# A change to a kernel

A Trainium2 kernel in raw Bass. Each change is traced through the code before it is run; then its result is given, and at the end why.

## The inputs

From the reference program:

~~~python
kernel_name = 'mk_adj_resnorm_d4_adj_r2_2f38fe'
~~~

The reference program's inputs, by name, type and shape:

~~~text
x: float32 [4096, 128]
adj: float32 [4096, 4096]
L0_gnn_W_msg: float32 [128, 128]
L0_gnn_b_msg: float32 [128]
L0_gnn_W_ih: float32 [384, 128]
L0_gnn_W_hh: float32 [384, 128]
L0_gnn_b_ih: float32 [384]
L0_gnn_b_hh: float32 [384]
L1_gnn_weight: float32 [128, 128]
L1_gnn_bias: float32 [128]
L2_gnn_Wq: float32 [128, 128]
L2_gnn_bq: float32 [128]
L2_gnn_Wk: float32 [128, 128]
L2_gnn_bk: float32 [128]
L2_gnn_Wv: float32 [128, 128]
L2_gnn_bv: float32 [128]
L2_gnn_Ws: float32 [128, 128]
L2_gnn_bs: float32 [128]
L2_gnn_Wb: float32 [384, 1]
L3_gnn_weight: float32 [128, 128]
L3_gnn_bias: float32 [128]
~~~

## The kernel

This version passes the check below. Parts that the changes do not touch are left out, as marked.

~~~python
from contextlib import ExitStack
import concourse.bass as bass
from concourse import mybir
F32 = mybir.dt.float32
F32R = mybir.dt.float32r
BF16 = mybir.dt.bfloat16
ALU = mybir.AluOpType
ACT = mybir.ActivationFunctionType
AX = mybir.AxisListType
P = 128
N = 4096
CONSTS = 6
WEIGHTS = 19
TILES = N // P
CHUNK = 512
CHUNKS = N // CHUNK
TPC = CHUNK // P
SLOTS = 8
JPS = TILES // SLOTS
H, C = 4, 32
BLOCK = 1024
BLOCKS = N // BLOCK
COLS = TPC * BLOCKS
UPB = BLOCK // P
SCORE_SCALE = 1.0 / float(C) ** 0.5
# ... lines 26 to 67 left out
    def bank(self, use):
        return self.BANKS[self.uses.index(use) % len(self.BANKS)]
# ... lines 70 to 81 left out
TURN_BANKS = TurnBanks()
# ... lines 83 to 85 left out
def build_program(nc, adj_cols, adj, x_tiles, x_t, w_msg, b_msg, w_ih, w_hh, b_ih, b_hh, w_gcn, b_gcn,
                  w_q, b_q, w_k, b_k, w_vs, b_vs, w_beta, w_hyp, b_hyp, out):
    x1_dram = nc.dram_tensor("x1_dram", [P, TILES * P], F32)
    x2_dram = nc.dram_tensor("x2_dram", [P, TILES * P], F32)
# ... lines 90 to 93 left out
    with ExitStack() as ctx:
        def sb(name, shape, dt=F32):
            return ctx.enter_context(nc.sbuf_tensor(name, shape, dt))
        def sem(name):
            return ctx.enter_context(nc.semaphore(name))
        k4 = sb("k4", [P, H, N], F32R)
        parts = sb("parts", [P, 2, CHUNK], F32R)
        stat_x = sb("stat_x", [P, TILES, P])
        stat_s = sb("stat_s", [P, TILES, P])
        arena = sb("arena", [P, 25600])
        ident = sb("ident", [P, P])
        early = sb("early", [P, 8 * P])
        wgcn, wq, wk, bgcn = [early[:, i * P:(i + 1) * P] for i in range(4)]
        wvs, bvs = early[:, 4 * P:6 * P], early[:, 6 * P:8 * P]
# ... lines 108 to 116 left out
        bmsg, bih, bhh, bq, bk = cut(1), cut(3), cut(3), cut(1), cut(1)
# ... lines 118 to 130 left out
        rowmax, rowsum, noedge, rrow = cut(4), cut(4), cut(4), cut(4)
        mix = cut(16)
# ... lines 133 to 137 left out
        RING = SLOTS * JPS * CHUNK
        ring = arena[:, 0:RING].rearrange("p (s j i) -> p s j i", s=SLOTS, j=JPS)
        stages = [arena[:, RING + i * CHUNK:RING + (i + 1) * CHUNK] for i in range(18)]
        agg_t, msg_t, xt_in, r_t, z_t, n_t, hn_t, y_t, x_new, x_new_t = stages[:10]
        colsum = arena[:, RING + 10 * CHUNK:RING + 12 * CHUNK]
        wih = arena[:, RING + 12 * CHUNK:RING + 12 * CHUNK + 384]
# ... lines 144 to 149 stand in the diff
        turned = arena[:, at:at + 4 * CHUNK].rearrange("p (s n) -> p s n", s=4)
        at += 4 * CHUNK
        adj_in = arena[:, at:at + 2 * BLOCK].rearrange("p (s n) -> p s n", s=2)
        at += 2 * BLOCK
        maskbias = [half_[:, i * BLOCK:(i + 1) * BLOCK] for half_ in
                    (arena[:, at:at + BLOCK].bitcast(BF16), early[:, :].bitcast(BF16)) for i in range(2)]
        at += BLOCK
        o_t, wide, o_n, root_g, x2_g, y_g, x3_g, mx_g = [arena[:, at + i * CHUNK:at + (i + 1) * CHUNK]
                                                        for i in range(8)]
        x3_t = wide
        bank = ctx.enter_context(nc.psum_tensor("bank", [P, 8, CHUNK], F32))
        def tiles(ap):
            return ap.rearrange("p (t f) -> p t f", f=P)
        def per_tile(row, n=TPC):
            return row.unsqueeze(1).to_broadcast([P, n, P])
        x_in = sem("x_in")
        weights_in = sem("weights_in")
        consts_set = sem("consts_set")
        bias_dve = sem("bias_dve")
        bias_act = sem("bias_act")
        bias_pool = sem("bias_pool")
        ring_landed = [sem(f"ring_landed{s}") for s in range(SLOTS)]
        ring_multiplied = sem("ring_multiplied")
        ring_summed = sem("ring_summed")
        half_summed = sem("half_summed")
        gru_pe, gru_act, gru_dve, gru_pool = [sem(f"gru_{e}") for e in ("pe", "act", "dve", "pool")]
        gru_xt_in, gru_x1_out = sem("gru_xt_in"), sem("gru_x1_out")
        GP = Steps("degree", "msg", "r", "z", "n_in", "n_hid", "y_turned", "x1_turned", "support")
        GA = Steps("agg", "msg", "r", "z", "n", "x1_t")
        GV = Steps("degree", "deg_on", "hn", "rhn", "npre", "diff", "zdiff", "nz", "y", "bn6", "bn", "x1", "dinv", "scaled")
        GG = Steps("deg_max", "deg_pow", "eps", "rstd")
        gcn_pe, gcn_act, gcn_dve, gcn_pool = [sem(f"gcn_{e}") for e in ("pe", "act", "dve", "pool")]
        gcn_x1_in, gcn_x2_out, gcn_root_out = sem("gcn_x1_in"), sem("gcn_x2_out"), sem("gcn_root_out")
        gcn_k_out, gcn_q_out, gcn_k4_in = sem("gcn_k_out"), sem("gcn_q_out"), sem("gcn_k4_in")
        CP = Steps("turned", "x2_turned", "k", "q", "vs")
        CA = Steps("agg", "x2_t", "k_hi", "q_hi")
        CV = Steps("self", "dinv", "y", "bn6", "bn", "x2", "k_lo", "q_lo", "v", "root")
        CG = Steps("x1_bias", "eps", "rstd")
        adj_landed = [sem(f"adj_landed{s}") for s in range(2)]
        q4_landed = [sem(f"q4_landed{s}") for s in range(2)]
        bias_ready = sem("bias_ready")
        scores_ready = sem("scores_ready")
        masked_ready = sem("masked_ready")
        shift_ready = sem("shift_ready")
        exp_ready = sem("exp_ready")
        unit_turned = sem("unit_turned")
# ... lines 196 to 202 stand in the diff
        TG = Steps("wsum", "pair", "rowsum", "noedge", "guard", "recip", "mix")
        att_pe, att_act, att_dve, att_pool = [sem(f"att_{e}") for e in ("pe", "act", "dve", "pool")]
        att_in, att_x3_out = sem("att_in"), sem("att_x3_out")
        AP_ = Steps("x3_turned", "mx")
        AA = Steps("ez", "x3_t", "mx", "ln_a", "ln_b", "tanh", "ln_c", "ln_d")
# ... lines 208 to 213 left out
        hyp_pe, hyp_act, hyp_dve, hyp_pool = [sem(f"hyp_{e}") for e in ("pe", "act", "dve", "pool")]
        hyp_in, hyp_out, hyp_sub = sem("hyp_in"), sem("hyp_out"), sem("hyp_sub")
        HP = Steps("turned")
# ... lines 217 to 221 left out
        def _(sp):
            def load_ring(layer, c, first):
                for s in range(SLOTS):
                    turn = layer * CHUNKS + c
                    if not first:
                        sp.wait_ge(ring_multiplied, (turn - 1) * SLOTS + s + 1)
                        if layer == 0 or is_zero(c):
                            sp.wait_ge(ring_summed, (turn - 1) * SLOTS + s + 1)
# ... lines 230 to 246 left out
            def load_queries(c, t, fresh):
                if not (fresh and t < 2):
                    sp.wait_ge(scores_ready, (c * TPC + t - 1) * BLOCKS * H)
# ... lines 250 to 262 left out
            def load_residuals(c):
# ... lines 264 to 266 left out
                sp.dma_start(x2_g, x2_dram[:, bass.ds(c * CHUNK, CHUNK)]).then_inc(att_in, 16)
                sp.dma_start(root_g, root_dram[:, bass.ds(c * CHUNK, CHUNK)]).then_inc(att_in, 16)
            def store_x3(c):
                sp.wait_ge(att_dve, AV(c, "x3"))
                sp.dma_start(x3_dram[:, bass.ds(c * CHUNK, CHUNK)], x3_g).then_inc(att_x3_out, 16)
            sp.wait_ge(ring_multiplied, 2 * CHUNKS * SLOTS)
            sp.wait_ge(gcn_dve, CV(CHUNKS - 1, "root"))
            sp.wait_ge(gcn_q_out, 64 * CHUNKS)
            sp.wait_ge(gcn_k4_in, 64 * CHUNKS)
            sp.wait_ge(gcn_root_out, 16 * CHUNKS)
            sp.wait_ge(gcn_x2_out, 16 * CHUNKS)
# ... lines 278 to 295 left out
        def _(pe):
            def turn4(dst_bank, src):
                for t in range(4):
                    last = pe.transpose(bank[:, dst_bank, t * P:(t + 1) * P], src[:, t * P:(t + 1) * P], ident[:, :])
                return last
# ... lines 301 to 311 left out
            def degree(c):
                pe.wait_ge(ring_summed, (c + 1) * SLOTS)
                for t in range(TPC):
                    for half_ in range(2):
                        last = pe.matmul(bank[:, 7, t:t + 1], colsum[:, half_ * CHUNK + t * P:half_ * CHUNK + (t + 1) * P],
                                         ones, start=(half_ == 0), stop=(half_ == 1))
                last.then_inc(gru_pe, 1)
            def message(c):
                pe.wait_ge(gru_act, GA(c, "agg"))
                pe.matmul(bank[:, 2, :], wmsg, agg_t, start=True, stop=True).then_inc(gru_pe, 1)
            def gates(c):
                pe.wait_ge(gru_act, GA(c, "msg"))
                pe.wait_ge(gru_xt_in, 16 * (c + 1))
                for g in range(2):
                    pe.matmul(bank[:, 3 + g, :], wih[:, g * P:(g + 1) * P], msg_t, start=True, stop=False)
                    pe.matmul(bank[:, 3 + g, :], whh[:, g * P:(g + 1) * P], xt_in, start=False,
                              stop=True).then_inc(gru_pe, 1)
                pe.matmul(bank[:, 5, :], wih[:, 2 * P:3 * P], msg_t, start=True, stop=True).then_inc(gru_pe, 1)
                pe.matmul(bank[:, 6, :], whh[:, 2 * P:3 * P], xt_in, start=True, stop=True).then_inc(gru_pe, 1)
            def turn_y(c):
                pe.wait_ge(gru_dve, GV(c, "y"))
                turn4(7, y_t).then_inc(gru_pe, 1)
            def turn_x1(c):
                pe.wait_ge(gru_dve, GV(c, "x1"))
                turn4(7, x_new).then_inc(gru_pe, 1)
            def support(c):
                pe.wait_ge(gru_act, GA(c, "x1_t"))
                for t in range(TPC):
                    last = pe.matmul(bank[:, 1, t * P:(t + 1) * P], x_new_t[:, t * P:(t + 1) * P], wgcn[:, :],
# ... lines 341 to 361 stand in the diff
            def run(hooks):
                for s in sorted(hooks):
                    for hook in hooks[s]:
                        hook()
            pe.wait_ge(x_in, 16)
            product(0, 0, {})
            pe.wait_ge(weights_in, 16 * WEIGHTS)
            pe.wait_ge(consts_set, CONSTS)
            with pe.Fori(1, CHUNKS) as c:
                pe.wait_ge(gru_act, GA(c - 1, "agg"))
# ... lines 372 to 379 stand in the diff
                product(1, c, gcn_hooks(c - 1))
            run(gcn_hooks(CHUNKS - 1))
            def scores(c, m, h, fresh):
                t, b = m // BLOCKS, m % BLOCKS
                if b == 0 and h == 0:
                    pe.wait_ge(q4_landed[t % 2], 64 * (2 * c + t // 2 + 1))
                if not (fresh and m == 0 and h < 2):
                    pe.wait_ge(masked_ready, (c * COLS + m) * H + h - 1)
                u = 2 * (h % 2)
                for i in range(BLOCK // CHUNK):
                    at_ = b * BLOCK + i * CHUNK
                    last = pe.matmul(bank[:, u + i, :], parts[:, t % 2, h * P:(h + 1) * P],
                                     k4[:, h, at_:at_ + CHUNK], start=True, stop=True)
                last.then_inc(scores_ready, 1)
            def turn_bank(c, first, use):
                prev, chunks = TURN_BANKS.before(use, first)
                if prev is None:
                    return
                if prev[0] == "unit":
                    k = prev[1] * UPB + prev[2]
                    if prev[2] in VECTOR_UNITS:
                        pe.wait_ge(unit_copied_dve, (c - chunks) * len(BY_VECTOR) + BY_VECTOR.index(k) + 1)
# ... lines 402 to 408 stand in the diff
                if u == 0:
                    pe.wait_ge(exp_ready, (c * COLS + n) * H + H)
                turn_bank(c, first, ("unit", n, u))
                b_ = TURN_BANKS.bank(("unit", n, u))
                for h in range(H):
                    last = pe.transpose(bank[:, b_, h * P:(h + 1) * P], cols[:, n % 4, h, u * P:(u + 1) * P],
                                        ident[:, :])
                last.then_inc(unit_turned, 1)
            def attend(c, k, first):
# ... lines 418 to 424 stand in the diff
                    pe.wait_ge(unit_copied_act, c * len(BY_SCALAR) + BY_SCALAR.index(k) + 1)
                for h in range(H):
                    last = pe.matmul(bank[h * C:(h + 1) * C, 7, b * P:(b + 1) * P],
                                     stat_x[:, b * UPB + u, h * C:(h + 1) * C], turned[:, k % 4, h * P:(h + 1) * P],
# ... lines 429 to 437 stand in the diff
                    turn_bank(body_c, False, ("x3",))
                turn4(dst, x3_g).then_inc(att_pe, 1)
            def mobius_product(c, dst, body_c=None):
                pe.wait_ge(att_act, AA(c, "x3_t"))
                if body_c is not None:
                    turn_bank(body_c, False, ("mx",))
                for t in range(TPC):
                    last = pe.matmul(bank[:, dst, t * P:(t + 1) * P], x3_t[:, t * P:(t + 1) * P], whyp[:, :],
                                     start=True, stop=True)
                last.then_inc(att_pe, 1)
            def attention(c, first, last_chunk):
                for n in range(COLS):
                    for u in range(UPB):
# ... lines 451 to 462 left out
                        if (n, u) == X3_AT and not first:
                            turn_x3(c - 1, TURN_BANKS.bank(("x3",)), c)
                        if (n, u) == MX_AT and not first:
                            mobius_product(c - 1, TURN_BANKS.bank(("mx",)), c)
# ... lines 467 to 469 left out
            pe.wait_ge(gcn_dve, CV(CHUNKS - 1, "root"))
            for i in range(SCORE_LEAD):
                scores(0, i // H, i % H, True)
# ... lines 473 to 475 left out
            attention(CHUNKS - 1, False, True)
            def turn_u(c):
                pe.wait_ge(hyp_act, HA(c, "agg"))
                turn4(1, agg_t).then_inc(hyp_pe, 1)
# ... lines 480 to 487 stand in the diff
                pe.wait_ge(hyp_act, HA(c - 1, "agg"))
                product(2, c, {0: [lambda: turn_u(c - 1)]})
            turn_u(last)
        @block.scalar
        def _(act):
            for ap, src in ((wmsg, w_msg), (wih, w_ih), (whh, w_hh), (bmsg, b_msg), (bih, b_ih), (bhh, b_hh),
                            (bq, b_q), (bk, b_k), (wgcn[:, :], w_gcn), (wq[:, :], w_q), (wk[:, :], w_k),
                            (wvs[:, :], w_vs), (whyp[:, :], w_hyp)):
# ... lines 496 to 505 left out
            def gru(c, first):
                if not first:
                    act.wait_ge(gru_dve, GV(c - 1, "y"))
                    act.wait_ge(gru_x1_out, 16 * c)
                act.dma_start(xt_in, x_t[:, bass.ds(c * CHUNK, CHUNK)]).then_inc(gru_xt_in, 16)
                act.wait_ge(ring_multiplied, (c + 1) * SLOTS)
                act.activation(agg_t, bank[:, 0, :], ACT.Copy).then_inc(gru_act, 1)
                act.wait_ge(gru_pe, GP(c, "msg"))
                act.activation(msg_t, bank[:, 2, :], ACT.Relu, bias=bmsg).then_inc(gru_act, 1)
                act.wait_ge(gru_pe, GP(c, "r"))
                act.activation(r_t, bank[:, 3, :], ACT.Tanh, bias=brz[:, 0:1], scale=0.5).then_inc(gru_act, 1)
                act.wait_ge(gru_pe, GP(c, "z"))
                act.activation(z_t, bank[:, 4, :], ACT.Tanh, bias=brz[:, 1:2], scale=0.5).then_inc(gru_act, 1)
                act.wait_ge(gru_dve, GV(c, "npre"))
                act.activation(n_t, hn_t, ACT.Tanh, bias=bih[:, 2:3]).then_inc(gru_act, 1)
                act.wait_ge(gru_dve, GV(c, "x1"))
                act.dma_start(x1_dram[:, bass.ds(c * CHUNK, CHUNK)], x_new).then_inc(gru_x1_out, 16)
                act.wait_ge(gru_pe, GP(c, "x1_turned"))
                act.activation(x_new_t, bank[:, 7, :], ACT.Copy).then_inc(gru_act, 1)
            gru(0, True)
            with act.Fori(1, CHUNKS) as c:
                gru(c, False)
            def gcn(c, first):
                if not first:
                    act.wait_ge(gcn_dve, CV(c - 1, "y"))
                else:
# ... lines 532 to 564 stand in the diff
                    act.wait_ge(shift_ready, c * COLS + m + 1)
                piece = cols[:, m % 4, h, :]
                i = b * H + h
                act.activation(piece, piece, ACT.Exp, bias=shift[:, t % 2, i:i + 1], scale=SCORE_SCALE,
                               accum_out=blocksum[:, t % 2, i:i + 1]).then_inc(exp_ready, 1)
            def copy_unit(c, n, u, first):
                k = n * UPB + u
                act.wait_ge(unit_turned, c * COLS * UPB + k + 1)
                if not (first and k < 4):
                    act.wait_ge(unit_used, c * COLS * UPB + k - 3)
                act.activation(turned[:, k % 4, :], bank[:, TURN_BANKS.bank(("unit", n, u)), :],
# ... lines 576 to 596 stand in the diff
                    act.activation(mx_g, bank[:, mx_bank, :], ACT.Copy).then_inc(att_act, 1)
                def logs(name):
                    act.wait_ge(att_pool, AG(c, name))
                    act.activation(t1, s3, ACT.Ln, bias=1.0, scale=1.0).then_inc(att_act, 1)
                    act.activation(t2, s3, ACT.Ln, bias=1.0, scale=-1.0).then_inc(att_act, 1)
# ... lines 602 to 606 left out
            def attention(c, first, last_chunk):
                post = {} if first else post_steps(c - 1, TURN_BANKS.bank(("x3",)), TURN_BANKS.bank(("mx",)), c * TPC)
                for n in range(COLS):
                    for u in range(UPB):
                        if n % BLOCKS == BLOCKS - 1 and u == 4:
                            block_weights(c, n // BLOCKS)
                        if n % BLOCKS == 0 and u == 2:
# ... lines 614 to 635 left out
            def hyperbolic(c, first):
# ... lines 637 to 640 left out
                act.dma_start(res_in, x3_dram[:, bass.ds(c * CHUNK, CHUNK)]).then_inc(hyp_in, 16)
                act.wait_ge(ring_multiplied, (2 * CHUNKS + c + 1) * SLOTS)
                act.activation(agg_t, bank[:, 0, :], ACT.Copy).then_inc(hyp_act, 1)
                act.wait_ge(hyp_pe, HP(c, "turned"))
                for t in range(TPC):
                    last = act.activation(y_t[:, t * P:(t + 1) * P], bank[:, 1, t * P:(t + 1) * P], ACT.Square,
                                          accum_out=s1[:, t:t + 1])
                last.then_inc(hyp_act, 1)
# ... lines 649 to 651 left out
                act.activation(t2, s3, ACT.Ln, bias=1.0, scale=1.0).then_inc(hyp_act, 1)
                act.activation(t3, s3, ACT.Ln, bias=1.0, scale=-1.0).then_inc(hyp_act, 1)
                act.wait_ge(hyp_pool, HG(c, "fac"))
                for t in range(TPC):
                    last = act.activation(msg_t[:, t * P:(t + 1) * P], bank[:, 1, t * P:(t + 1) * P], ACT.Relu,
                                          scale=s5[:, t:t + 1])
                last.then_inc(hyp_act, 1)
                act.wait_ge(hyp_act, HA(c, "w"))
                for t in range(TPC):
                    last = act.activation(y_t[:, t * P:(t + 1) * P], msg_t[:, t * P:(t + 1) * P], ACT.Square,
                                          accum_out=s6[:, t:t + 1])
                last.then_inc(hyp_act, 1)
# ... lines 664 to 666 left out
                act.dma_start(out[:, bass.ds(c * CHUNK, CHUNK)], x_new).then_inc(hyp_out, 16)
# ... lines 668 to 671 left out
        def _(dve):
            def row_stats(src, sem_):
                for t in range(TPC):
                    last = dve.bn_stats(bn6[:, 6 * t:6 * t + 6], src[:, t * P:(t + 1) * P])
                last.then_inc(sem_, 1)
            def mean_and_var(sem_, st, c):
                dve.wait_ge(sem_, st(c, "bn6"))
                dve.nop(nofuse=True)
                for t in range(TPC):
                    last = dve.bn_aggr(mean_var[:, t, :], bn6[:, 6 * t:6 * t + 6])
                last.then_inc(sem_, 1)
# ... lines 683 to 685 left out
            def normalise(dst, src):
                for t in range(TPC):
                    last = dve.tensor_scalar(dst[:, t * P:(t + 1) * P], src[:, t * P:(t + 1) * P],
                                             mean_var[:, t, 0:1], rstd[:, t:t + 1], ALU.subtract, ALU.mult)
                return last
            dve.wait_ge(weights_in, 16 * WEIGHTS)
            dve.tensor_tensor(wbo[:, :], wbo[:, :], wb3, ALU.add).then_inc(bias_dve, 1)
            dve.tensor_tensor(wbr[:, :], wbr[:, :], wb3, ALU.subtract).then_inc(bias_dve, 1)
            dve.tensor_tensor(brz, bih[:, 0:2], bhh[:, 0:2], ALU.add).then_inc(bias_dve, 1)
# ... lines 695 to 701 left out
            def sum_slot(c, s, fresh):
# ... lines 703 to 705 left out
                if s == 0:
                    if not fresh:
                        dve.wait_ge(gru_pe, GP(c - 1, "degree"))
                    dve.tensor_tensor(colsum, lo, hi, ALU.add).then_inc(ring_summed, 1)
                else:
                    dve.wait_ge(ring_summed, c * SLOTS + s)
                    dve.tensor_tensor(colsum, colsum, lo, ALU.add).then_inc(half_summed, 1)
                    dve.wait_ge(half_summed, c * (SLOTS - 1) + s)
                    dve.tensor_tensor(colsum, colsum, hi, ALU.add).then_inc(ring_summed, 1)
            def gru_steps(c):
                def degree():
                    dve.wait_ge(gru_pe, GP(c, "degree"))
                    dve.tensor_scalar(deg, bank[:, 7, 0:4], 1.0, None, ALU.add).then_inc(gru_dve, 1)
                    dve.wait_ge(gru_dve, GV(c, "degree"))
                    dve.tensor_scalar(deg_on, deg, 0.0, None, ALU.is_gt).then_inc(gru_dve, 1)
                def gate():
                    dve.wait_ge(gru_pe, GP(c, "n_hid"))
                    dve.tensor_scalar(hn_t, bank[:, 6, :], bhh[:, 2:3], 0.5, ALU.add, ALU.mult).then_inc(gru_dve, 1)
                    dve.wait_ge(gru_dve, GV(c, "hn"))
                    dve.wait_ge(gru_act, GA(c, "r"))
                    dve.scalar_tensor_tensor(hn_t, r_t, 1.0, hn_t, ALU.add, ALU.mult).then_inc(gru_dve, 1)
                    dve.wait_ge(gru_dve, GV(c, "rhn"))
                    dve.tensor_tensor(hn_t, bank[:, 5, :], hn_t, ALU.add).then_inc(gru_dve, 1)
                def blend():
                    dve.wait_ge(gru_act, GA(c, "n"))
                    dve.tensor_tensor(y_t, xt_in, n_t, ALU.subtract).then_inc(gru_dve, 1)
                    dve.wait_ge(gru_dve, GV(c, "diff"))
                    dve.scalar_tensor_tensor(y_t, z_t, 1.0, y_t, ALU.add, ALU.mult).then_inc(gru_dve, 1)
                    dve.wait_ge(gru_dve, GV(c, "zdiff"))
                    dve.scalar_tensor_tensor(y_t, y_t, 0.5, n_t, ALU.mult, ALU.add).then_inc(gru_dve, 1)
                    dve.wait_ge(gru_dve, GV(c, "nz"))
                    dve.tensor_tensor(y_t, y_t, xt_in, ALU.add).then_inc(gru_dve, 1)
# ... lines 738 to 740 left out
                def norm():
                    dve.wait_ge(gru_pool, GG(c, "rstd"))
                    normalise(x_new, bank[:, 7, :]).then_inc(gru_dve, 1)
                def scale():
                    dve.wait_ge(gru_pool, GG(c, "deg_pow"))
                    dcol = dinv[:, bass.ds(c * TPC, TPC)]
                    dve.tensor_tensor(dcol, deg, deg_on, ALU.mult).then_inc(gru_dve, 1)
                    dve.wait_ge(gru_dve, GV(c, "dinv"))
                    dve.wait_ge(gru_pe, GP(c, "support"))
                    dve.tensor_tensor(stat_s[:, bass.ds(c * TPC, TPC), :], tiles(bank[:, 1, :]),
                                      dcol.unsqueeze(2).to_broadcast([P, TPC, P]), ALU.mult).then_inc(gru_dve, 1)
                return {0: [degree], 2: [gate, blend], 4: [stats], 5: [norm], 7: [scale]}
            def sums(c, fresh, steps):
                for s in range(SLOTS):
# ... lines 755 to 759 left out
                sums(c, False, gru_steps(c - 1))
            last_steps = gru_steps(CHUNKS - 1)
            for s in sorted(last_steps):
                for step in last_steps[s]:
# ... lines 764 to 770 stand in the diff
                dve.wait_ge(gcn_pool, CG(c, "x1_bias"))
                for t in range(TPC):
                    s_ = slice(t * P, (t + 1) * P)
                    last = dve.scalar_tensor_tensor(y_n[:, s_], y_n[:, s_], deg[:, t:t + 1], res_in[:, s_],
                                                    ALU.mult, ALU.add)
                last.then_inc(gcn_dve, 1)
                dve.wait_ge(gcn_dve, CV(c, "y"))
                norm_stats(y_n, gcn_dve, CV, c)
# ... lines 779 to 790 stand in the diff
                for k, dst in ((0, stat_x[:, bass.ds(c * TPC, TPC), :]), (1, tiles(root_out))):
                    if k == 1 and not is_zero(c):
                        dve.wait_ge(gcn_root_out, 16 * c)
                    dve.tensor_tensor(dst, both[:, :, k, :], per_tile(bvs[:, k * P:(k + 1) * P]),
                                      ALU.add).then_inc(gcn_dve, 1)
# ... lines 796 to 798 left out
            def mask(c, m, h, first):
                t, b = m // BLOCKS, m % BLOCKS
# ... lines 801 to 804 left out
                dve.wait_ge(scores_ready, (c * COLS + m) * H + h + 1)
                dve.nop(nofuse=True)
                i = b * H + h
                dve.tensor_tensor_reduce(out=cols[:, m % 4, h, :],
                                         in0=bank[:, 2 * (h % 2):2 * (h % 2) + 2, :].rearrange("p b n -> p (b n)"),
                                         in1=maskbias[m % 4], scale=1.0, scalar=LOWEST, op0=ALU.add,
                                         op1=ALU.max, accum_out=blockmax[:, t % 2, i:i + 1]).then_inc(masked_ready, 1)
                if h == H - 1:
                    dve.wait_ge(masked_ready, (c * COLS + m) * H + H)
                    dve.tensor_scalar(shift[:, t % 2, b * H:(b + 1) * H], blockmax[:, t % 2, b * H:(b + 1) * H],
                                      -SCORE_SCALE, None, ALU.mult).then_inc(shift_ready, 1)
            def copy_unit(c, n, u, first):
                k = n * UPB + u
                dve.wait_ge(unit_turned, c * COLS * UPB + k + 1)
                if not (first and k < 4):
                    dve.wait_ge(unit_used, c * COLS * UPB + k - 3)
                dve.tensor_copy(turned[:, k % 4, :], bank[:, TURN_BANKS.bank(("unit", n, u)), :]).then_inc(unit_copied_dve, 1)
            def below_max(c, t):
# ... lines 823 to 844 stand in the diff
                    dve.tensor_reduce(zz, tiles(y_g), AX.X, ALU.add).then_inc(att_dve, 1)
                def gate():
                    dve.wait_ge(att_act, AA(c, "ez"))
                    dve.tensor_scalar(ez, ez, 1.0, None, ALU.add).then_inc(att_dve, 1)
# ... lines 849 to 853 left out
                def norm():
                    dve.wait_ge(att_pool, AG(c, "rstd"))
                    normalise(x3_g, y_g).then_inc(att_dve, 1)
                def norm_x3():
                    dve.wait_ge(att_pool, AG(c, "x3sq"))
                    dve.tensor_reduce(xx, tiles(y_g), AX.X, ALU.add).then_inc(att_dve, 1)
                def norm_mx():
                    dve.wait_ge(att_pool, AG(c, "mxsq"))
                    dve.tensor_reduce(mm, tiles(y_g), AX.X, ALU.add).then_inc(att_dve, 1)
                def bias_mx():
                    dve.wait_ge(att_pool, AG(c, "mxhb"))
                    dve.tensor_reduce(mh, tiles(root_g), AX.X, ALU.add).then_inc(att_dve, 1)
                def norm_h():
                    dve.wait_ge(att_pool, AG(c, "hsq"))
                    dve.tensor_reduce(hh, tiles(y_g), AX.X, ALU.add).then_inc(att_dve, 1)
# ... lines 869 to 891 left out
            dve.wait_ge(ring_multiplied, 2 * CHUNKS * SLOTS)
# ... lines 893 to 904 left out
            def hyperbolic(c):
                dve.wait_ge(hyp_pool, HG(c, "fh"))
                dve.tensor_tensor(y_n, msg_t, res_in, ALU.add).then_inc(hyp_dve, 1)
# ... lines 908 to 912 left out
                normalise(x_new, y_n).then_inc(hyp_dve, 1)
# ... lines 914 to 917 left out
        def _(pool):
# ... lines 919 to 932 left out
            def stage(sem_, st):
                def step(c, name, ins):
                    ins.then_inc(sem_, 1)
                    pool.wait_ge(sem_, st(c, name))
                    pool.nop(nofuse=True)
                return step
            def rsqrt_var(c, step):
                pool.nop(nofuse=True)
                step(c, "eps", pool.tensor_scalar(rstd, mean_var[:, :, 1], LN_EPS, None, ALU.add))
                step(c, "rstd", pool.tensor_tensor(rstd, rstd, minus_half, ALU.pow))
            def gru(c):
                step = stage(gru_pool, GG)
                pool.wait_ge(gru_dve, GV(c, "deg_on"))
# ... lines 946 to 948 left out
                pool.wait_ge(gru_dve, GV(c, "bn"))
# ... lines 950 to 952 left out
                gru(c)
            def gcn(c):
                step = stage(gcn_pool, CG)
                pool.wait_ge(gcn_x1_in, 16 * (c + 1))
# ... lines 957 to 962 stand in the diff
                                   k4_dram[bass.ds(c, 1), g, :, :, :].rearrange("o h c n -> (o c) h n")
                                   ).then_inc(gcn_k4_in, 16)
# ... lines 965 to 970 stand in the diff
                    pool.wait_ge(masked_ready, (c * COLS + m - 3) * H)
                pool.nop(nofuse=True)
                pool.tensor_scalar(maskbias[m % 4], adj_in[:, m % 2, :], 0.0, MASKED, ALU.is_equal,
                                   ALU.mult).then_inc(bias_ready, 1)
            def post_steps(c):
                step = stage(att_pool, AG)
                def tt(name, out_, a, b, op):
                    step(c, name, pool.tensor_tensor(out_, a, b, op))
                def ts(name, out_, a, x, op, y=None, op2=None):
                    if op2 is None:
                        step(c, name, pool.tensor_scalar(out_, a, x, None, op))
# ... lines 982 to 988 stand in the diff
                    tt("z", y_g, y_g, mx_g, ALU.add)
                def residual_terms():
                    tt("diff", root_g, root_g, o_n, ALU.subtract)
                    tt("sum", x2_g, x2_g, o_n, ALU.add)
                def blend():
                    pool.wait_ge(att_dve, AV(c, "beta"))
                    tt("root_b", tiles(root_g), tiles(root_g), beta.unsqueeze(2).to_broadcast([P, TPC, P]), ALU.mult)
                    tt("y", y_g, root_g, x2_g, ALU.add)
# ... lines 997 to 1040 left out
                def mobius_sum():
                    tt("bias_b", tiles(root_g), per_tile(hbias[:, :]), s7.unsqueeze(2).to_broadcast([P, TPC, P]),
                       ALU.mult)
                    tt("mx_a", tiles(mx_g), tiles(mx_g), s6.unsqueeze(2).to_broadcast([P, TPC, P]), ALU.mult)
                    tt("h", mx_g, mx_g, root_g, ALU.add)
# ... lines 1046 to 1051 left out
                def factor():
                    pool.wait_ge(att_act, AA(c, "ln_d"))
                    tt("fa", t1, t1, t2, ALU.subtract)
                    ts("fa_half", t1, t1, 0.5, ALU.mult)
                    tt("hn_inv", s1, s1, minus_one, ALU.pow)
                    tt("fac", s1, s1, t1, ALU.mult)
                    tt("xt", stat_s[:, bass.ds(c * TPC, TPC), :], tiles(mx_g), s1.unsqueeze(2).to_broadcast([P, TPC, P]),
                       ALU.mult)
                return {3: beta_terms, 5: residual_terms, 8: blend, 10: rs, 13: x3sq, 16: mx_terms, 18: norms,
# ... lines 1061 to 1068 stand in the diff
                step(g, "rowsum", pool.tensor_tensor(rowsum, mix2[:, 0:H], mix2[:, H:2 * H], ALU.add))
                step(g, "noedge", pool.tensor_scalar(noedge, rowsum, 0.0, None, ALU.is_equal))
                step(g, "guard", pool.tensor_tensor(rowsum, rowsum, noedge, ALU.add))
                step(g, "recip", pool.tensor_tensor(rrow, rowsum, minus_one, ALU.pow))
                step(g, "mix", pool.tensor_tensor(mix.rearrange("p (b h) -> p b h", h=H),
                                                  mix.rearrange("p (b h) -> p b h", h=H),
                                                  rrow.unsqueeze(1).to_broadcast([P, BLOCKS, H]), ALU.mult))
# ... lines 1076 to 1100 left out
            def hyperbolic(c):
# ... lines 1102 to 1110 left out
                pool.tensor_tensor(t2, t2, t3, ALU.subtract).then_inc(hyp_sub, 1)
# ... lines 1112 to 1164 left out
~~~

## The check

Each version is built for the chip and then run in the instruction-level simulator with its race detector on. The run must end, and the outputs must be finite and agree with the reference within bounds. A version can fail by a data race, a semaphore race, a deadlock, NaN or inf, wrong values, a read of memory that it has not written, or a refusal by the build. The simulator fills memory that was never written with NaN and refuses most reads of bytes that still belong to an earlier tile.

## Change 1, to the kernel above

~~~diff
--- before.py
+++ after.py
@@ -144,6 +144,9 @@
         whh = arena[:, RING + 13 * CHUNK:RING + 13 * CHUNK + 384]
         wmsg = arena[:, RING + 14 * CHUNK:RING + 14 * CHUNK + 128]
         res_in, root_out, y_n = stages[15:18]
+        agg1_t, x2_new, x2_new_t = stages[10:13]
+        k_parts, q_parts = [arena[:, RING + i * CHUNK:RING + (i + 2) * CHUNK].bitcast(F32R).rearrange(
+            "p (k n) -> p k n", k=2) for i in (2, 13)]
         wb3, bias_sq = root_out[:, 0:P], root_out[:, P:2 * P]
         cols = arena[:, 0:4 * H * BLOCK].rearrange("p (s h n) -> p s h n", s=4, h=H)
         at = 4 * H * BLOCK
@@ -196,7 +199,7 @@
         unit_copied_act = sem("unit_copied_act")
         unit_copied_dve = sem("unit_copied_dve")
         unit_used = sem("unit_used")
-        tile_pe, tile_act, tile_dve, tile_pool = [sem(f"tile_{e}") for e in ("pe", "act", "dve", "pool")]
+        rows_pe, rows_act, rows_dve, rows_pool = [sem(f"rows_{e}") for e in ("pe", "act", "dve", "pool")]
         TP = Steps("turned")
         TA = Steps("weights", "copied")
         TV = Steps("rowmax", "below", "wide", "out")
@@ -341,21 +344,21 @@
                                      start=True, stop=True)
                 last.then_inc(gru_pe, 1)
             def gru_hooks(c, support_at=SLOTS - 1):
-                return {0: [lambda: degree(c), lambda: message(c)], 1: [lambda: gates(c)], 3: [lambda: turn_y(c)],
-                        5: [lambda: turn_x1(c)], support_at: [lambda: support(c)]}
+                return {0: [lambda: degree(c), lambda: message(c)], 1: [lambda: gates(c)], 4: [lambda: turn_y(c)],
+                        6: [lambda: turn_x1(c)], support_at: [lambda: support(c)]}
             def turn_agg(c):
                 pe.wait_ge(gcn_act, CA(c, "agg"))
-                turn4(1, agg_t).then_inc(gcn_pe, 1)
+                turn4(7, agg1_t).then_inc(gcn_pe, 1)
             def turn_x2(c):
                 pe.wait_ge(gcn_dve, CV(c, "x2"))
-                turn4(1, x_new).then_inc(gcn_pe, 1)
+                turn4(7, x2_new).then_inc(gcn_pe, 1)
             def project(c):
                 pe.wait_ge(gcn_act, CA(c, "x2_t"))
-                pe.matmul(bank[:, 3, :], wk[:, :], x_new_t, start=True, stop=True).then_inc(gcn_pe, 1)
-                pe.matmul(bank[:, 4, :], wq[:, :], x_new_t, start=True, stop=True).then_inc(gcn_pe, 1)
+                pe.matmul(bank[:, 4, :], wk, x2_new_t, start=True, stop=True).then_inc(gcn_pe, 1)
+                pe.matmul(bank[:, 7, :], wq, x2_new_t, start=True, stop=True).then_inc(gcn_pe, 1)
                 for t in range(TPC):
                     last = pe.matmul(bank[:, 5 + t // 2, (t % 2) * 256:(t % 2) * 256 + 256],
-                                     x_new_t[:, t * P:(t + 1) * P], wvs[:, :], start=True, stop=True)
+                                     x2_new_t[:, t * P:(t + 1) * P], wvs, start=True, stop=True)
                 last.then_inc(gcn_pe, 1)
             def gcn_hooks(c):
                 return {0: [lambda: turn_agg(c)], 4: [lambda: turn_x2(c)], 5: [lambda: project(c)]}
@@ -372,8 +375,9 @@
                 product(0, c, gru_hooks(c - 1))
             pe.wait_ge(gru_act, GA(CHUNKS - 1, "agg"))
             pe.wait_ge(gru_dve, GV(CHUNKS - 2, "scaled"))
-            hooks = gru_hooks(CHUNKS - 1, support_at=6)
-            hooks[6] = hooks[6] + [lambda: pe.wait_ge(gru_dve, GV(CHUNKS - 1, "scaled"))]
+            hooks = gru_hooks(CHUNKS - 1)
+            hooks[5] = hooks.pop(6)
+            hooks[6] = hooks.pop(SLOTS - 1) + [lambda: pe.wait_ge(gru_dve, GV(CHUNKS - 1, "scaled"))]
             product(1, 0, hooks)
             with pe.Fori(1, CHUNKS) as c:
                 pe.wait_ge(gcn_act, CA(c - 1, "agg"))
@@ -402,7 +406,7 @@
                     else:
                         pe.wait_ge(unit_copied_act, (c - chunks) * len(BY_SCALAR) + BY_SCALAR.index(k) + 1)
                 elif prev[0] == "out":
-                    pe.wait_ge(tile_dve, TV((c - chunks) * TPC + prev[1] // BLOCKS - 1, "wide"))
+                    pe.wait_ge(rows_dve, TV((c - chunks) * TPC + prev[1] // BLOCKS - 1, "wide"))
                 else:
                     pe.wait_ge(att_act, AA(c - chunks - 1, {"x3": "x3_t", "mx": "mx"}[prev[0]]))
             def turn_unit(c, n, u, first):
@@ -418,7 +422,7 @@
                 n, u = k // UPB, k % UPB
                 t, b = n // BLOCKS, n % BLOCKS
                 if b == 0 and u == 0 and not (first and t == 0):
-                    pe.wait_ge(tile_act, TA(c * TPC + t - 1, "copied"))
+                    pe.wait_ge(rows_act, TA(c * TPC + t - 1, "copied"))
                 if u in VECTOR_UNITS:
                     pe.wait_ge(unit_copied_dve, c * len(BY_VECTOR) + BY_VECTOR.index(k) + 1)
                 else:
@@ -429,9 +433,9 @@
                                      start=(u == 0), stop=(u == UPB - 1))
                 last.then_inc(unit_used, 1)
             def turn_out(c, t, body_c, first, use):
-                pe.wait_ge(tile_act, TA(c * TPC + t, "copied"))
+                pe.wait_ge(rows_act, TA(c * TPC + t, "copied"))
                 turn_bank(body_c, first, use)
-                turn4(TURN_BANKS.bank(use), o_t).then_inc(tile_pe, 1)
+                turn4(TURN_BANKS.bank(use), o_t).then_inc(rows_pe, 1)
             def turn_x3(c, dst, body_c=None):
                 pe.wait_ge(att_dve, AV(c, "x3"))
                 if body_c is not None:
@@ -480,8 +484,8 @@
             last = CHUNKS - 1
             pe.wait_ge(att_pool, AG(last - 1, "xt"))
             def final_out():
-                pe.wait_ge(tile_act, TA(last * TPC + TPC - 1, "copied"))
-                turn4(1, o_t).then_inc(tile_pe, 1)
+                pe.wait_ge(rows_act, TA(last * TPC + TPC - 1, "copied"))
+                turn4(1, o_t).then_inc(rows_pe, 1)
             product(2, 0, {0: [final_out], 2: [lambda: turn_x3(last, 2)], 3: [lambda: mobius_product(last, 3)],
                            6: [lambda: pe.wait_ge(att_pool, AG(last, "xt"))]})
             with pe.Fori(1, CHUNKS) as c:
@@ -532,33 +536,38 @@
                     act.wait_ge(gru_x1_out, 16 * CHUNKS)
                 act.dma_start(res_in, x1_dram[:, bass.ds(c * CHUNK, CHUNK)]).then_inc(gcn_x1_in, 16)
                 act.wait_ge(ring_multiplied, (CHUNKS + c + 1) * SLOTS)
-                act.activation(agg_t, bank[:, 0, :], ACT.Copy).then_inc(gcn_act, 1)
+                act.activation(agg1_t, bank[:, 0, :], ACT.Copy).then_inc(gcn_act, 1)
+                if not first:
+                    store_projections(c - 1)
                 act.wait_ge(gcn_dve, CV(c, "x2"))
-                act.dma_start(x2_dram[:, bass.ds(c * CHUNK, CHUNK)], x_new).then_inc(gcn_x2_out, 16)
+                act.dma_start(x2_dram[:, bass.ds(c * CHUNK, CHUNK)], x2_new).then_inc(gcn_x2_out, 16)
                 act.wait_ge(gcn_pe, CP(c, "x2_turned"))
-                act.activation(x_new_t, bank[:, 1, :], ACT.Copy).then_inc(gcn_act, 1)
+                act.activation(x2_new_t, bank[:, 7, :], ACT.Copy).then_inc(gcn_act, 1)
                 act.wait_ge(gcn_pe, CP(c, "k"))
                 if not first:
+                    act.wait_ge(gcn_k_out, 64 * c)
+                act.activation(k_parts[:, 0, :], bank[:, 4, :], ACT.Identity, bias=bk).then_inc(gcn_act, 1)
+                act.wait_ge(gcn_pe, CP(c, "q"))
+                if not first:
                     act.wait_ge(gcn_q_out, 64 * c)
-                act.activation(parts[:, 0, :], bank[:, 3, :], ACT.Identity, bias=bk).then_inc(gcn_act, 1)
+                act.activation(q_parts[:, 0, :], bank[:, 7, :], ACT.Identity, bias=bq).then_inc(gcn_act, 1)
+            def store_projections(c):
                 act.wait_ge(gcn_act, CA(c, "k_hi"))
                 act.wait_ge(gcn_dve, CV(c, "k_lo"))
                 for g in range(4):
                     act.dma_start(k4_dram[bass.ds(c, 1), g, :, :, :].rearrange("o h c n -> (o h c) n"),
-                                  parts[:, g % 2, :].bitcast(F32)).then_inc(gcn_k_out, 16)
-                act.wait_ge(gcn_pe, CP(c, "q"))
-                act.wait_ge(gcn_k_out, 64 * (c + 1))
-                act.activation(parts[:, 0, :], bank[:, 4, :], ACT.Identity, bias=bq).then_inc(gcn_act, 1)
+                                  k_parts[:, g % 2, :].bitcast(F32)).then_inc(gcn_k_out, 16)
                 act.wait_ge(gcn_act, CA(c, "q_hi"))
                 act.wait_ge(gcn_dve, CV(c, "q_lo"))
                 for g in range(4):
                     act.dma_start(q4_dram[bass.ds(c, 1), g, :, :, :].rearrange("o h c n -> (o h c) n"),
-                                  parts[:, g // 2, :].bitcast(F32)).then_inc(gcn_q_out, 16)
+                                  q_parts[:, g // 2, :].bitcast(F32)).then_inc(gcn_q_out, 16)
                 act.wait_ge(gcn_dve, CV(c, "root"))
                 act.dma_start(root_dram[:, bass.ds(c * CHUNK, CHUNK)], root_out).then_inc(gcn_root_out, 16)
             gcn(0, True)
             with act.Fori(1, CHUNKS) as c:
                 gcn(c, False)
+            store_projections(CHUNKS - 1)
             def exponent(c, m, h):
                 t, b = m // BLOCKS, m % BLOCKS
                 if h == 0:
@@ -576,21 +585,21 @@
                                ACT.Copy).then_inc(unit_copied_act, 1)
             def block_weights(c, t):
                 g = c * TPC + t
-                act.wait_ge(tile_dve, TV(g, "below"))
-                act.activation(mix, mix, ACT.Exp, scale=SCORE_SCALE).then_inc(tile_act, 1)
+                act.wait_ge(rows_dve, TV(g, "below"))
+                act.activation(mix, mix, ACT.Exp, scale=SCORE_SCALE).then_inc(rows_act, 1)
             def copy_out(c, t):
                 g = c * TPC + t
                 act.wait_ge(unit_used, (g + 1) * BLOCKS * UPB)
                 if not is_zero(g):
-                    act.wait_ge(tile_pe, TP(g - 1, "turned"))
-                act.activation(o_t, bank[:, 7, :], ACT.Copy).then_inc(tile_act, 1)
+                    act.wait_ge(rows_pe, TP(g - 1, "turned"))
+                act.activation(o_t, bank[:, 7, :], ACT.Copy).then_inc(rows_act, 1)
             def post_steps(c, x3_bank, mx_bank, wide_free):
                 def beta_exp():
                     act.wait_ge(att_dve, AV(c, "zz"))
                     act.activation(ez, zz, ACT.Exp, scale=-1.0).then_inc(att_act, 1)
                 def copy_x3():
                     act.wait_ge(att_pe, AP_(c, "x3_turned"))
-                    act.wait_ge(tile_dve, TV(wide_free, "out"))
+                    act.wait_ge(rows_dve, TV(wide_free, "out"))
                     act.activation(x3_t, bank[:, x3_bank, :], ACT.Copy).then_inc(att_act, 1)
                 def copy_mx():
                     act.wait_ge(att_pe, AP_(c, "mx"))
@@ -764,7 +773,7 @@
                     step()
             def gcn(c):
                 dve.wait_ge(gcn_pe, CP(c, "turned"))
-                dve.tensor_tensor(tiles(y_n), tiles(bank[:, 1, :]), stat_s[:, bass.ds(c * TPC, TPC), :],
+                dve.tensor_tensor(tiles(y_n), tiles(bank[:, 7, :]), stat_s[:, bass.ds(c * TPC, TPC), :],
                                   ALU.add).then_inc(gcn_dve, 1)
                 dve.tensor_copy(deg, dinv[:, bass.ds(c * TPC, TPC)]).then_inc(gcn_dve, 1)
                 dve.wait_ge(gcn_dve, CV(c, "dinv"))
@@ -779,12 +788,12 @@
                 dve.wait_ge(gcn_pool, CG(c, "rstd"))
                 if not is_zero(c):
                     dve.wait_ge(gcn_x2_out, 16 * c)
-                normalise(x_new, y_n).then_inc(gcn_dve, 1)
+                normalise(x2_new, y_n).then_inc(gcn_dve, 1)
                 dve.wait_ge(gcn_act, CA(c, "k_hi"))
-                dve.scalar_tensor_tensor(parts[:, 1, :], bank[:, 3, :], bk, parts[:, 0, :].bitcast(F32), ALU.add,
+                dve.scalar_tensor_tensor(k_parts[:, 1, :], bank[:, 4, :], bk, k_parts[:, 0, :].bitcast(F32), ALU.add,
                                          ALU.subtract).then_inc(gcn_dve, 1)
                 dve.wait_ge(gcn_act, CA(c, "q_hi"))
-                dve.scalar_tensor_tensor(parts[:, 1, :], bank[:, 4, :], bq, parts[:, 0, :].bitcast(F32), ALU.add,
+                dve.scalar_tensor_tensor(q_parts[:, 1, :], bank[:, 7, :], bq, q_parts[:, 0, :].bitcast(F32), ALU.add,
                                          ALU.subtract).then_inc(gcn_dve, 1)
                 dve.wait_ge(gcn_pe, CP(c, "vs"))
                 both = bank[:, 5:7, :].rearrange("p b (t k f) -> p (b t) k f", t=2, k=2)
@@ -823,22 +832,22 @@
                 g = c * TPC + t
                 bm = blockmax[:, t % 2, :].rearrange("p (b h) -> p b h", h=H)
                 dve.wait_ge(masked_ready, (g + 1) * BLOCKS * H)
-                dve.tensor_reduce(rowmax, bm.rearrange("p b h -> p h b"), AX.X, ALU.max).then_inc(tile_dve, 1)
-                dve.wait_ge(tile_dve, TV(g, "rowmax"))
+                dve.tensor_reduce(rowmax, bm.rearrange("p b h -> p h b"), AX.X, ALU.max).then_inc(rows_dve, 1)
+                dve.wait_ge(rows_dve, TV(g, "rowmax"))
                 dve.tensor_tensor(mix.rearrange("p (b h) -> p b h", h=H), bm,
-                                  rowmax.unsqueeze(1).to_broadcast([P, BLOCKS, H]), ALU.subtract).then_inc(tile_dve, 1)
+                                  rowmax.unsqueeze(1).to_broadcast([P, BLOCKS, H]), ALU.subtract).then_inc(rows_dve, 1)
             def weigh(c, t, b_):
                 g = c * TPC + t
-                dve.wait_ge(tile_pool, TG(g, "mix"))
-                dve.wait_ge(tile_pe, TP(g, "turned"))
+                dve.wait_ge(rows_pool, TG(g, "mix"))
+                dve.wait_ge(rows_pe, TP(g, "turned"))
                 dve.tensor_tensor(wide.rearrange("p (k f) -> p k f", f=C), bank[:, b_, :].rearrange("p (k f) -> p k f", f=C),
-                                  mix.unsqueeze(2).to_broadcast([P, BLOCKS * H, C]), ALU.mult).then_inc(tile_dve, 1)
+                                  mix.unsqueeze(2).to_broadcast([P, BLOCKS * H, C]), ALU.mult).then_inc(rows_dve, 1)
             def add_blocks(c, t):
                 g = c * TPC + t
-                dve.wait_ge(tile_dve, TV(g, "wide"))
+                dve.wait_ge(rows_dve, TV(g, "wide"))
                 dve.tensor_reduce(o_n[:, t * P:(t + 1) * P].rearrange("p (f h) -> p h f", h=H),
                                   wide.rearrange("p (b h f) -> p h f b", b=BLOCKS, h=H), AX.X,
-                                  ALU.add).then_inc(tile_dve, 1)
+                                  ALU.add).then_inc(rows_dve, 1)
             def post_steps(c):
                 def beta_logit():
                     dve.wait_ge(att_pool, AG(c, "z"))
@@ -957,6 +966,7 @@
                 step(c, "x1_bias", pool.tensor_tensor(tiles(res_in), tiles(res_in), per_tile(bgcn[:, :]), ALU.add))
                 pool.wait_ge(gcn_dve, CV(c, "bn"))
                 rsqrt_var(c, step)
+            def load_k4(c):
                 pool.wait_ge(gcn_k_out, 64 * (c + 1))
                 for g in range(4):
                     pool.dma_start(k4[g * C:(g + 1) * C, :, bass.ds(c * CHUNK, CHUNK)].bitcast(F32),
@@ -965,6 +975,8 @@
             gcn(0)
             with pool.Fori(1, CHUNKS) as c:
                 gcn(c)
+                load_k4(c - 1)
+            load_k4(CHUNKS - 1)
             def mask_bias(c, m, first):
                 pool.wait_ge(adj_landed[m % 2], 16 * (c * COLS // 2 + m // 2 + 1))
                 if not (first and m < 4):
@@ -982,7 +994,7 @@
                     else:
                         step(c, name, pool.tensor_scalar(out_, a, x, y, op, op2))
                 def beta_terms():
-                    pool.wait_ge(tile_dve, TV(c * TPC + TPC - 1, "out"))
+                    pool.wait_ge(rows_dve, TV(c * TPC + TPC - 1, "out"))
                     pool.wait_ge(att_in, 32 * (c + 1))
                     tt("zo", tiles(y_g), tiles(o_n), per_tile(wbo[:, :]), ALU.mult)
                     tt("zr", tiles(mx_g), tiles(root_g), per_tile(wbr[:, :]), ALU.mult)
@@ -1061,8 +1073,8 @@
                         20: argument, 22: coefficients, 24: mobius_sum, 28: norms_h, 31: factor}
             def block_mix(c, t):
                 g = c * TPC + t
-                step = stage(tile_pool, TG)
-                pool.wait_ge(tile_act, TA(g, "weights"))
+                step = stage(rows_pool, TG)
+                pool.wait_ge(rows_act, TA(g, "weights"))
                 pool.wait_ge(exp_ready, (g + 1) * BLOCKS * H)
                 step(g, "wsum", pool.tensor_tensor(mix2, mix, blocksum[:, t % 2, :], ALU.mult))
                 step(g, "pair", pool.tensor_tensor(mix2[:, 0:2 * H], mix2[:, 0:2 * H], mix2[:, 2 * H:4 * H], ALU.add))
~~~

### Trace

1. Hunks in order.
 - Names: `agg1_t, x2_new, x2_new_t` = stages 10, 11, 12. `k_parts` = stages 2-3 and `q_parts` = stages 13-14, both as F32R.
 - Rename `tile_*` to `rows_*`, in every later hunk too.
 - PE gru hooks: turn_y 3→4, turn_x1 5→6.
 - PE gcn: turn_agg and turn_x2 move from bank 1 to bank 7. K moves from bank 3 to bank 4, and Q from bank 4 to bank 7.
 - Peeled `product(1, 0)`: hooks at 0, 1, 4, 5 and 6.
 - ACT gcn: `agg1_t`, `x2_new` and `x2_new_t` are used. The stores move to `store_projections(c - 1)`, issued after the next chunk's agg copy, with one tail call.
 - DVE gcn: reads bank 7, writes `x2_new`, and uses `k_parts` and `q_parts`.
 - Pool: the K loads move to `load_k4(c - 1)` after `gcn(c)`, with one tail call.

2. Do the new buffers fit, and do they hit live data? RING = 8*4*512 = 16384, and 18 stages of 512 end at 25600, the arena width. Stages 10-11 are `colsum`, last read by degree(7) on PE. ACT's first `agg1_t` write waits `ring_multiplied` 72, after degree(7) on the in-order matmul stream. ACT had also waited `x1_turned` of chunk 7. DVE writes `x2_new` after a `turned` wait, later on the same stream. Stages 12-14 are `wih`, `whh` and `wmsg`, last read by gates(7) and message(7), before the gcn transposes. Stages 2-3 are `xt_in` and `r_t`. Their last DVE reader precedes `GV(7, "scaled")`, which PE waits before it ends `product(1, 0)`. Closed.

3. Do the attention buffers overwrite a store in flight? `turned` spans stages 0-3, and `root_g` and `x2_g` are stages 13-14. SP waits `gcn_q_out` 64*8 before it loads residuals. It also waits `gcn_k4_in` 512, whose loads wait `gcn_k_out`; scores need `q4_landed` from SP, and `turned` is written later than scores. Closed by the SP waits.

4. Do the moved gru hooks cycle? In chunk c, DVE step 2 yields y(c-1), PE hook 4 turns it, and DVE step 4 takes statistics. Step 5 yields x1, hook 6 turns it, ACT copies it, hook 7 makes support, and step 7 scales. DVE sums need landed slots, DVE's own earlier sums and, at slot 0, `degree`(c-1), which PE issues in hook 0. Those loads need the previous turn's `ring_multiplied` and `ring_summed`, both already reached. In the peeled product, support is still at 6, followed by the `scaled` wait. `hooks.pop(6)` precedes the new assignment to key 6, so nothing is lost. No cycle.

5. Do the deferred stores cycle? ACT gcn(1): wait y(0), load x1, wait `ring_multiplied` 80, copy agg(1), store_projections(0). The store waits k_hi(0), q_hi(0), k_lo(0), q_lo(0) and root(0). DVE reaches root(0) after `vs`(0), issued in hook 5 of `product(1, 1)`. DVE chunk 1 then waits `gcn_x2_out` 16, issued in gcn(0), and `gcn_root_out` 16, issued in the store just traced. ACT then waits `gcn_k_out` 64 and `gcn_q_out` 64, also issued. In the middle (c=4), the thresholds 256 match four stores. The tail store(7) brings 512. Pool load_k4(c-1) waits 64*c, then the tail waits 512. No cycle.

6. Parts reuse: ACT writes `k_parts[:, 0, :]` of chunk c after `gcn_k_out` 64*c, so after k_lo(c-1) and its DMAs. DVE writes half 1 after k_hi(c). The Q pair follows the same pattern with `gcn_q_out`. `x2_new_t` is rewritten after `x2_turned`(c), which counts past `vs`(c-1). `agg1_t` is rewritten after y(c-1), past `turned`(c-1). These SBUF reuses close.

7. PSUM bank 7 has several users in the gcn layer. Within chunk c: turn_agg writes, DVE self reads, turn_x2 writes after x2(c), ACT x2_t reads, Q writes after x2_t(c), then ACT q_hi and DVE q_lo read. Each write is ordered after the preceding reads inside the chunk. Bank 4 for K(c) follows x2(c), which is later on DVE than k_lo(c-1).

8. Across chunks the next writer is turn_agg(c+1), by `turn4(7, agg1_t)`. Is it after q_lo(c), which reads `bank[:, 7, :]`? With c=0, Q(0) is written in hook 5 of `product(1, 1)`. ACT q_hi(0) makes `gcn_act` 4. DVE then does `dve.wait_ge(gcn_act, CA(c, "q_hi"))` and q_lo(0), which makes `gcn_dve` 8. PE at loop c=2 waits `CA(1, "agg")` = 5, and turn_agg(1) waits the same value.

9. What does value 5 imply? ACT copies agg(1) after waiting `CV(0, "y")` (value 3) and `ring_multiplied` 80. The y wait lies well before q_lo(0). The multiplied count comes from PE itself. The ACT wait on `CV(0, "q_lo")` sits in `store_projections(0)`, called after the agg copy. Value 5 therefore proves q_hi(0) done, so the ACT read is safe, and says nothing of q_lo(0).

10. Could another path order it? PE waits between Q(0) and turn_agg(1) are ring slots and `CA(1, "agg")`; `product`'s own lines are left out, but its ring loads in layer 1 with c≠0 wait only `ring_multiplied`, by `if layer == 0 or is_zero(c)`. The printed loop holds no `gcn_dve` wait before turn_agg; turn_x2(1) waits one, but at hook 4. Pool offers nothing, since ACT's `gcn` waits on no Pool semaphore before agg(1). Formerly agg(1) came after the q_lo wait, and the turn used bank 1 while Q used bank 4. Both protections are gone.

11. The pair is thus a DVE read of the whole of bank 7 against TensorE writes of the same bank on all quadrants. The Trainium skill's PSUM page says any two engines on one bank and quadrant at the same time collide, and a semaphore must guard the bank. In time, slots 6 and 7 usually give q_lo room, but this is only a likelihood; no wait states it. The middle pair, q_lo(3) against turn_agg(4), has the same shape, and the last, q_lo(6) against turn_agg(7) in the run after the loop, does too.

12. Remaining places: banks 5-6 are rewritten after x2(c), past root(c-1) on DVE. Attention starts after `CV(7, "root")`, past q_lo(7). Transposes and matmuls write fp32 in one bank each. `wk`, `wq` and `wvs` without `[:, :]` are the same views. Every printed `tile_*` use is renamed. No further fault.

13. Weighing: no deadlock, unwritten read or illegal operand emerges. The one fault is the missing order between q_lo(c) and turn_agg(c+1) on bank 7, first at q_lo(0) against turn_agg(1). Values would probably come out right by timing, so the forecast is that the race detector objects first. The remaining doubt is the hidden body of `product` and how the detector judges order.

Verdict before the run: it fails with a data race (chance of passing: 13 in 100).

### Result

The version failed with a data race.

~~~text
PsumBankConflict: PSUM bank conflict (core 0): PE WRITE(bank) and the earlier DVE READ(bank) both use PSUM bank 7, partitions 0-31, and nothing orders them: the earlier instruction is DVE instruction #330 and engine PE is only synchronized with DVE instructions through #328.
Prior Instruction I-7938 : DVE TensorScalarPtr wait:S[gcn_act]>=4 out=[dt.float32r@arena_set+23552:[[25600, 128], [1, 512]]] in=[dt.float32@bank_set+3584:[[4096, 128], [1, 512]], dt.float32@small_set+7:[[340, 128], [1, 1]], dt.float32@arena_set+23040:[[25600, 128], [1, 512]]] op0=AluOpType.add reverse0=False op1=AluOpType.subtract reverse1=False apply_transpose=False is_tensor_scalar_addr=False is_scalar_tensor_tensor=True is_tensor_tensor_scan=False negate_second_output=False  update:S[gcn_dve]++1
Current Instruction I-971 :  PE Matmult wait:S[gcn_act]>=R[PE_tmp_958] out=[dt.float32@bank_set+3584:[[4096, 128], [1, 128]]] in=[dt.float32@ident_set:[[128, 128], [1, 128]], dt.float32@arena_set+21504:[[25600, 128], [1, 128]]] start_tensor_calc=True stop_tensor_calc=True is_transpose=True tile_size=(128, 128) tile_position=(0, 0) 
~~~

## Trying a fix

Step 8 found this: DVE #330, waiting gcn_act 4, is q_lo(0) reading bank 7; PE I-971 is turn_agg(1), ordered only through #328, the x2_new write. A PE wait after each project(c) must cover q_lo(c); that placement avoids negative counts.

~~~diff
--- before.py
+++ after.py
@@ -362,5 +362,6 @@
                 last.then_inc(gcn_pe, 1)
             def gcn_hooks(c):
-                return {0: [lambda: turn_agg(c)], 4: [lambda: turn_x2(c)], 5: [lambda: project(c)]}
+                return {0: [lambda: turn_agg(c)], 4: [lambda: turn_x2(c)], 5: [lambda: project(c)],
+                        SLOTS - 1: [lambda: pe.wait_ge(gcn_dve, CV(c, "q_lo"))]}
             def run(hooks):
                 for s in sorted(hooks):
~~~

The wait at hook 7 puts q_lo(c) before every later turn_agg(c + 1), in the loop and in the final run. Its counts run from 8 to 78. DVE needs only k_hi(c) and q_hi(c), which ACT issues before its next ring_multiplied wait, so no cycle appears. Bank 4 and banks 5 to 6 stay ordered through x2(c + 1). The doubt is product's left-out body and a fault hidden behind the first. Chance of passing: 88 in 100.

The patched version passed the check.

The run confirms that the `q_lo` wait closes the fault, and no second one showed behind it; the version was not run on a chip. It cures it by adding the missing order. The wait stands in `product`, ahead of the turn that needs it, and the final wait for 78 is covered by the `root` wait after it. Bank 3, which no printed gcn line uses after the change and which in the gru layer `gates(7)` writes for the last time, in `product(1, 0)`, was another place for Q. "Step 8 found this": step 8 asks; steps 9 and 10 answer.

## Why change 1 failed

The deciding rule is on the Trainium skill's PSUM page: two engines on one bank and quadrant at the same time must be kept apart by a semaphore, since the hardware does not arbitrate. Before the change, ACT waited for `q_lo` ahead of its next agg copy, and Q and the turn had separate banks. On a chip the two accesses can meet, with error 1004 or wrong data, or a late q_lo can read overwritten values; this was not run on one.

The trace in hindsight. The forecast was right, and by the real cause; steps 8 to 10 decided it and hold. The numbers hold on recount: `ring_multiplied` 80 is (8 + 1 + 1) × 8, and 72 is (8 + 0 + 1) × 8. Step 10 leaned on the left-out body of `product`; the message settles that nothing hidden there orders the pair. Step 3 leans on left-out SP lines for the query loads. Step 11's remark that slots usually give q_lo room was a guess about time, which no run shows. The patched version passed, which bears out step 12 as far as the check can see: no further fault showed.

To carry over. When a change puts two uses in one PSUM bank and also moves a wait later, recount what the next writer's semaphore value proves for each reader on each engine: here it covered the ScalarE read of bank 7 but not the VectorE one.
